# A change to a kernel

A Trainium2 kernel in raw Bass. Each change is traced through the code before it is run; then its result is given, and at the end why.

## The inputs

From the reference program:

~~~python
kernel_name = 'mk_gps_d1_gnn_r8_4bd44c'
~~~

The reference program's inputs, by name, type and shape:

~~~text
x: float32 [6250, 256]
src: int32 [206250]
dst: int32 [206250]
edge_type_16: int32 [206250]
L0_gnn_W_rel: float32 [16, 256, 256]
L0_gnn_W_self: float32 [256, 256]
L0_gnn_bias: float32 [256]
L0_mix_W_qkv: float32 [256, 768]
L0_mix_b_qkv: float32 [768]
L0_mix_W_out: float32 [256, 256]
L0_mix_b_out: float32 [256]
L0_ffn_sW1: float32 [256, 256]
L0_ffn_sb1: float32 [256]
L0_ffn_sW2: float32 [256, 128]
L0_ffn_sb2: float32 [128]
L0_ffn_sW3: float32 [128, 256]
L0_ffn_sb3: float32 [256]
L0_ffn_eW1: float32 [4, 256, 128]
L0_ffn_eb1: float32 [4, 128]
L0_ffn_eW2: float32 [4, 128, 64]
L0_ffn_eb2: float32 [4, 64]
L0_ffn_eW3: float32 [4, 64, 256]
L0_ffn_eb3: float32 [4, 256]
L0_ffn_gW: float32 [256, 4]
L0_ffn_gb: float32 [4]
~~~

## The kernel

This version passes the check below. Parts that the changes do not touch are left out, as marked.

~~~python
from contextlib import ExitStack
from math import ceil, floor, sqrt
import numpy as np
import concourse.bass as bass
from concourse import mybir
from concourse.alu_op_type import AluOpType as ALU
F32 = mybir.dt.float32
F16 = mybir.dt.float16
I32 = mybir.dt.int32
ACT = mybir.ActivationFunctionType
AX = mybir.AxisListType
P = 128
D = 256
H = D // P
R = 16
N = 6250
E = 206250
T = -(-N // P)
TAIL = N - (T - 1) * P
NP = T * P
GN = 128
GT = P // GN
NG = T * GT
PAIRS = GN * R
DEG = E / N
FWD, BWD = 18, 17
SHARED = FWD - 1
BLOCKS = FWD + BWD
CAP = BLOCKS * P
HALF = FWD * P
HALVES = 2 * T
MASKED = HALF - 5 * P
FAR = 2.0 ** 20
TB = GT * BLOCKS
BANK_N = 32
ROWS, ROW = 110, E // 110
FETCH = E // 75
EPAD = E + CAP
PADDST = 8191
PAD_EDGES = ceil((NP - N) * DEG)
SCALE = 64.0
EPS_LN, EPS_DIV, EPS_NORM = 1e-5, 1e-7, 1e-12
Z = 4.3
CH = 7
XBUFS = TBUFS = 4
NEB = -(-E // P)
RH = R // 4
REL_LOADS = H * R // RH
MS = 3
L1 = 1 + -(-(T - 1) // MS)
PS = 3
J2 = (T - L1) // 2
EX, EH1, EH2 = 4, 128, 64
BIAS = 4 * D + EX
POST_C = 16 + P * H + 1 + P
RB = 5
OH = 12
U_AT = 3
AHEAD = 8
MSLOT = TB // MS
TAIL_TB = TB - 4
PSLOT = 2 * TB // PS
PE_AT = ((0, 1, 3, 10, 12, 17), (0, 9, 10, 16, 18, 21), (0, 9, 10, 16, 18, 21))
ACT_AT = ((1, 2, 5, 5, 7, 8, 13), (2, 9, 11, 12, 13, 14, 19), (2, 9, 11, 12, 13, 14, 19))
DVE_AT = ((0, 2, 4, 6, 8, 10, 14, 18), (1, 4, 10, 11, 14, 16, 20, 22), (1, 4, 10, 11, 14, 16, 20, 22))
# ... lines 66 to 68 left out
def in_tail(t, b):
    return isinstance(t, int) and t == T - 1 and b >= TAIL_TB
def shared_got(four, place):
    return four * (16 * (4 * RB - 3)) + 16 * (RB if place < 0 else 2 * RB + (RB - 1) * place)
def reach(b):
    lo = floor(P * b / DEG - Z * sqrt((DEG - 1) * P * b / DEG) / DEG)
    hi = ceil(P * (b + 1) / DEG + Z * sqrt((DEG - 1) * P * (b + 1) / DEG) / DEG) + 1
    return max(lo, 0), min(hi, GN)
GP_FWD, GP_BWD = 0, FWD + 1
GP_HALF = GN // 8
def windows():
    out = [reach(b) for b in range(FWD)]
    for b in range(BWD):
        lo, hi = reach(BWD - 1 - b)
        out.append((GN - hi, GN - lo))
    for first, base in ((GP_FWD, 0), (GP_BWD, GN // 2)):
        for b in range(GP_HALF):
            n, (lo, hi) = base + 8 * (b // 2), out[first + b]
            out[first + b] = (min(lo, n), max(hi, n + 8))
    return out
WIN = windows()
W16_ACT_AT = (12, 14)
WMAX = max(hi - lo for lo, hi in WIN) * R
QUARTERS = GN // BANK_N
IN_QUARTER = [[b for b, (lo, hi) in enumerate(WIN) if lo < (q + 1) * BANK_N and hi > q * BANK_N]
              for q in range(QUARTERS)]
FIRST = [bs[0] for bs in IN_QUARTER]
LAST = [bs[-1] for bs in IN_QUARTER]
assert min(lo for lo, _ in WIN[TAIL_TB:]) >= TAIL and TB - RB < TAIL_TB
assert FIRST[2] > LAST[0] + 1 and FIRST[3] > LAST[1] + 1 and FIRST[0] == 0 and LAST[3] == TB - 1
def build(nc, x, src, dst, etype, w_rel, w_self, g_bias, w_qkv, b_qkv, w_out, b_out, s_w1, s_b1,
# ... lines 100 to 102 left out
    with ctx:
        def sb(name, shape, dt=F32):
            return ctx.enter_context(nc.sbuf_tensor(name, shape, dt))
        def sem(name):
            return ctx.enter_context(nc.semaphore(name))
        table = nc.dram_tensor("table", (NP, 2 * D), F16).ap()
        sums_t = nc.dram_tensor("sums_t", (2 * NG * PAIRS, 2 * D), F16).ap()
        sums_d = nc.dram_tensor("sums_d", (NG * PAIRS, D), F32).ap()
        xnt_d = nc.dram_tensor("xnt_d", (T, P, 2 * D), F16).ap()
        q2nt_d = nc.dram_tensor("q2nt_d", (T, P, D), F32).ap()
        u_d = nc.dram_tensor("u_d", (T, P, D), F32).ap()
        src_p = nc.dram_tensor("src_p", (EPAD,), I32).ap()
        dst_p = nc.dram_tensor("dst_p", (EPAD,), I32).ap()
        typ_p = nc.dram_tensor("typ_p", (EPAD,), I32).ap()
# ... lines 117 to 123 left out
        wr = sb("wr", [P, 3, H, R, D], F16)
        wown = sb("wown", [P, H, 2 * D])
        wvo = wown[:, :, 0:D]
        wkq16 = sb("wkq16", [P, 3, H, 2 * D], F16)
        wown16 = sb("wown16", [P, 3, H, 2 * D], F16)
        wkq = sb("wkq", [P, H, 2 * D])
        m1 = sb("m1", [P, H, D])
        sw1 = sb("sw1", [P, H, D])
        ew1 = sb("ew1", [P, H, EX, EH1])
        sw2 = sb("sw2", [P, H, P])
        ew2 = sb("ew2", [P, EX, EH2])
        sw3 = sb("sw3", [P, D])
        ew3 = sb("ew3", [P, H, D])
        gw = sb("gw", [P, H, EX])
        bias_row = sb("bias_row", [1, BIAS])
# ... lines 139 to 168 left out
        ring_f = ring[:, :, :].rearrange("p a b -> p (a b)").bitcast(F32)
        def chunk(flat, width):
            return flat.rearrange("p (a b) -> p a b", b=width)
        xc = [chunk(ring_f[:, j * CH * D:(j + 1) * CH * D], D) for j in range(XBUFS)]
        ring_h = ring[:, :, :].rearrange("p a b -> p (a b)")
        s_h, s_h2 = (own[:, :, :, :].rearrange("p a b c -> p (a b c)") for own in (s_hi, s_lo))
        work_h = work[:, 12:12 + CH, :].rearrange("p a b -> p (a b)").bitcast(F16)
        tabc = [chunk(own, 2 * D) for own in (ring_h[:, 2 * XBUFS * CH * D:2 * (XBUFS + 1) * CH * D],
                                              s_h[:, 0:2 * CH * D], s_h2[:, 0:2 * CH * D], work_h)]
        work_f = work[:, :, :].rearrange("p a b -> p (a b)")
        rows = work_f[0:ROWS, 0:ROW].bitcast(I32)
        steps = hot[:, :, :].rearrange("p a b -> p (a b)")[0:ROWS, 0:ROW]
        assert ROW <= 12 * D and (XBUFS + 1) * CH <= TB
        wr_f = wr[:, :, :, :, :].rearrange("p a b c d -> p (a b c d)").bitcast(F32)
        src_w, dst_w, typ_w, srcf_w = (wr_f[0:HALVES, j * FETCH:(j + 1) * FETCH] for j in range(4))
        src_g, dst_g, typ_g = (own[:, 0:HALF].bitcast(I32) for own in (src_w, dst_w, typ_w))
# ... lines 185 to 217 left out
        banks = [ctx.enter_context(nc.psum_tensor(f"bank{i}", [P, 512], F32)) for i in range(8)]
        GB = banks[4]
        B5, B6, B7 = banks[5:8]
        names = """search_in consts_in x_in0 x_in1 x_in2 x_in3 weights_in mixing_in bias_in rel_in0 rel_in1 pad_made edges_pad
            rows_in next_in tail_in order_done ln_done ln_scaled sd_ready xn_ready hi_ready lo_ready tab_out0 tab_out1 tab_out2 tab_out3 rf_ready rf_wide
            row_ready row_got start_ready spans_ready places_made edges_got edges_kf srcf_ready turned turned_k turned_s prep_dve
            prep_act rel_lo mixw_pe idx_ready keys_ready hot_ready blocks_used hi_done lo_done w_done xg_in
# ... lines 225 to 231 left out
        x_in, tab_out, rel_in = ([s[f"{n}{buf}"] for buf in range(k)]
                                 for n, k in (("x_in", XBUFS), ("tab_out", TBUFS), ("rel_in", 2)))
        got = [sem(f"got{i}") for i in range(TB // RB)]
        block = ctx.enter_context(nc.Block())
        def chunk_rows(c):
            return slice(c * CH * P, (c + 1) * CH * P)
        def turned_part(k):
            return [(o, (4 * k, min(4, n - 4 * k))) for o, n in enumerate((FWD, BWD))]
        NC_P = T // CH
        STORES = [len(range(buf, NC_P, TBUFS)) for buf in range(TBUFS)]
        LAST_P, LAST_J = divmod(N - (NC_P - 1) * CH * P, CH)
        SPRAY = LAST_P // 16 * 16
        LAST_X = (NC_P - 1) % XBUFS
        assert HALF <= FETCH and ROW <= FETCH and E % FETCH == 0 and E - BWD * P + PAD_EDGES > E - FETCH
        assert NC_P == 7 and T % CH == 0 and 96 <= SPRAY < LAST_P < P and LAST_J
        ENDING = BWD * P - PAD_EDGES
        @block.sync
        def _(sp):
            sp.dma_start(ident[:, :], c_ident).then_inc(s["search_in"], 16)
            sp.dma_start(group_c[:, :], c_group).then_inc(s["search_in"], 16)
            sp.dma_start(rows, dst.rearrange("(r c) -> r c", c=ROW)).then_inc(s["rows_in"], 16)
            def ln_in(c):
                own, first = xc[c % XBUFS], c * CH * P
                if c < NC_P - 1:
                    sp.dma_start(own, x[first:first + CH * P, :].rearrange("(p j) d -> p j d", j=CH))\
                      .then_inc(x_in[c % XBUFS], 16)
                    return
                sp.wait_ge(s["pad_made"], 1)
                for p0, p1 in ((0, SPRAY), (SPRAY, LAST_P)):
                    sp.dma_start(own[p0:p1, :, :], x[first + p0 * CH:first + p1 * CH, :]
                                 .rearrange("(p j) d -> p j d", j=CH)).then_inc(x_in[c % XBUFS], 16)
                sp.dma_start(own[LAST_P:LAST_P + 1, 0:LAST_J, :],
                             x[first + LAST_P * CH:N, :].rearrange("(p j) d -> p j d", p=1))\
                  .then_inc(x_in[c % XBUFS], 16)
            def ln_out(c):
                sp.wait_ge(s["lo_ready"], c + 1)
                if c + XBUFS < NC_P:
                    ln_in(c + XBUFS)
                sp.dma_start(table[c * CH * P:(c + 1) * CH * P, :].rearrange("(p j) d -> p j d", j=CH),
                             tabc[c % TBUFS]).then_inc(tab_out[c % TBUFS], 16)
            ln_in(0)
            ln_in(1)
            ln_in(2)
            ln_in(3)
            for c in range(NC_P):
                ln_out(c)
            sp.dma_start(post_c[:, :], c_post).then_inc(s["consts_in"], 16)
            def rel_load(k):
                h, r0 = k * RH // R, k * RH % R
                if k >= 2:
                    sp.wait_ge(s["rel_lo"], k - 1)
                sp.dma_start(wstage[k % 2], w_rel[r0:r0 + RH, h * P:(h + 1) * P, :].rearrange("r p c -> p r c"))\
                  .then_inc(rel_in[k % 2], 16)
            sp.wait_ge(s["order_done"], 1)
            sp.dma_start(wq_s, w_qkv.rearrange("(h p) c -> p h c", p=P)).then_inc(s["mixing_in"], 16)
            sp.dma_start(wo_s, w_out.rearrange("(h p) c -> p h c", p=P)).then_inc(s["mixing_in"], 16)
            sp.dma_start(wown[:, :, D:2 * D], w_self.rearrange("(h p) c -> p h c", p=P))\
              .then_inc(s["mixing_in"], 16)
            sp.wait_ge(tab_out[TBUFS - 1], STORES[TBUFS - 1] * 16)
            rel_load(0)
            rel_load(1)
            def m_load(m):
                if not isinstance(m, int) or m:
                    sp.wait_ge(s["m_xn"], m)
                sp.dma_start(tab_m, table[bass.ds(m * P, P), :]).then_inc(s["m_in"], 16)
            def m_store(m):
                sp.wait_ge(s["m_xnt"], m + 1)
                sp.dma_start(xnt_d[bass.ds(m, 1), :, :].rearrange("o p d -> (o p) d"), xnt_m)\
                  .then_inc(s["m_xnt_out"], 16)
            def m_store_q(m):
                sp.wait_ge(s["m_qtc"], m + 1)
                sp.dma_start(q2nt_d[bass.ds(m, 1), :, :].rearrange("o p d -> (o p) d"), q2nt)\
                  .then_inc(s["m_q_out"], 16)
            def g_load(t, m_now):
                sp.wait_ge(s["m_xnt_out"], m_now * 16)
                if not isinstance(t, int) or t:
                    sp.wait_ge(s["u_ready"], t)
                sp.dma_start(xnt_g[:, :, :, :].rearrange("p w h n -> p (w h n)"),
                             xnt_d[bass.ds(t, 1), :, :].rearrange("o p d -> (o p) d"))\
                  .then_inc(s["xg_in"], 16)
                if isinstance(t, int) and t == T - 1:
                    sp.dma_start(x_g[0:TAIL, :], x[(T - 1) * P:N, :]).then_inc(s["xg_in"], 16)
                else:
                    sp.dma_start(x_g[:, :], x[bass.ds(t * P, P), :]).then_inc(s["xg_in"], 16)
            def g_store(t):
                sp.wait_ge(s["u_ready"], t + 1)
                sp.dma_start(u_d[bass.ds(t, 1), :, :].rearrange("o p d -> (o p) d"), u_g[:, :])\
                  .then_inc(s["u_out"], 16)
            for dram, tile in ((s_w1, sw1), (s_w2, sw2), (g_w, gw)):
                sp.dma_start(tile[:, :, :], dram.rearrange("(h p) c -> p h c", p=P))\
                  .then_inc(s["weights_in"], 16)
            for k in range(2, REL_LOADS):
                rel_load(k)
            for h in range(H):
                sp.dma_start(ew1[:, h, :, :], e_w1[:, h * P:(h + 1) * P, :].rearrange("e p c -> p e c"))\
                  .then_inc(s["weights_in"], 16)
            sp.dma_start(ew2[:, :, :], e_w2.rearrange("e p c -> p e c")).then_inc(s["weights_in"], 16)
            sp.dma_start(sw3[:, :], s_w3).then_inc(s["weights_in"], 16)
            sp.dma_start(ew3[:, :, :], e_w3.rearrange("e p c -> (e p) c").rearrange("(h q) c -> q h c", h=H))\
              .then_inc(s["weights_in"], 16)
            sp.wait_ge(s["mix_dve"], 1)
            for k in range(3):
# ... lines 334 to 362 left out
            def p_load(p, stored):
                if not isinstance(p, int) or p:
                    sp.wait_ge(s["p_x1"], p)
                sp.dma_start(q2nt_p, q2nt_d[bass.ds(p, 1), :, :].rearrange("o p d -> (o p) d"))\
                  .then_inc(s["p_in"], 16)
                if isinstance(p, int) and p == T - 1:
                    return
                sp.wait_ge(s["u_out"], stored * 16)
                sp.dma_start(u_p, u_d[bass.ds(p, 1), :, :].rearrange("o p d -> (o p) d"))\
                  .then_inc(s["p_in"], 16)
            def p_store(p):
                sp.wait_ge(s["p_out"], p + 1)
                if isinstance(p, int) and p == T - 1:
                    sp.dma_start(out[(T - 1) * P:N, :], o_p[0:TAIL, :]).then_inc(s["out_done"], 16)
                else:
                    sp.dma_start(out[bass.ds(p * P, P), :], o_p).then_inc(s["out_done"], 16)
# ... lines 379 to 401 left out
                sp.wait_ge(tab_out[buf], STORES[buf] * 16)
        @block.gpsimd
        def _(pool):
            pool.memset(ones[:, :], 1.0).then_inc(s["idx_ready"], 1)
            pool.memset(zeros[:, :], 0.0).then_inc(s["idx_ready"], 1)
            pool.memset(hot_v[:, :], 1.0).then_inc(s["idx_ready"], 1)
            pool.memset(idx_t[:, NG:NG + GT, :], 0)
# ... lines 409 to 413 left out
            pool.iota(iota16[:, :], [[1, PAIRS]], base=0, channel_multiplier=0,
                      allow_small_or_imprecise_dtypes=True).then_inc(s["consts_in"], 1)
            def ln_pool(c):
                own = tabc[c % TBUFS]
                pool.wait_ge(s["hi_ready"], c + 1)
                pool.tensor_tensor(own[:, :, D:2 * D], xc[c % XBUFS], own[:, :, 0:D], ALU.subtract)\
                    .then_inc(s["lo_ready"], 1)
            pool.wait_ge(s["row_ready"], 1)
            pool.indirect_dma_start(srcf_g[:, 0:ROW].bitcast(I32), None,
                                    dst.rearrange("(r c) -> r c", c=ROW),
                                    bass.IndirectOffsetOnAxis(ap=ei[0:HALVES, 0:1], axis=0),
                                    bounds_check=ROWS - 1, oob_is_err=False).then_inc(s["row_got"], 16)
            ln_pool(0)
            pool.wait_ge(s["tail_in"], 6 * 16)
            pool.wait_ge(s["start_ready"], 1)
            for full, own in ((dst, dst_w), (src, src_w), (etype, typ_w)):
                pool.indirect_dma_start(own.bitcast(I32), None, full.rearrange("(r c) -> r c", c=FETCH),
                                        bass.IndirectOffsetOnAxis(ap=ei[0:HALVES, 1:2], axis=1),
                                        bounds_check=E - FETCH, oob_is_err=False).then_inc(s["edges_got"], 16)
            for c in range(1, NC_P):
                ln_pool(c)
                if c == LAST_X:
                    pool.wait_ge(s["lo_ready"], c + 1)
                    pool.memset(xc[c][96:P, :, :], 0.0).then_inc(s["pad_made"], 1)
                    pool.wait_ge(s["pad_made"], 1)
            pool.wait_ge(s["turned_s"], 5)
            for buf in range(TBUFS):
                pool.wait_ge(tab_out[buf], STORES[buf] * 16)
            def indices(t, parity):
                pool.tensor_copy(idx_now[:, parity, :],
                                 idx_t[:, bass.ds(GT * t, GT), :].rearrange("p g b -> p (g b)"))\
                    .then_inc(s["idx_ready"], 1)
# ... lines 446 to 467 left out
            def gather_all(own):
                indices(0, 0)
                gather(0, 0, own)
                with pool.Fori(0, T // 4 - 1) as k:
                    for place in range(4):
                        gather(4 * k + (1 + place), 1 - place % 2, own, k, place)
                for place in range(4):
                    gather(T - 4 + place, 1 - place % 2, own, T // 4 - 1, place)
# ... lines 476 to 479 left out
            with pool.If(general > 0):
                for k, (full, own) in enumerate(((dst_p, dst), (src_p, src), (typ_p, etype))):
                    pool.dma_start(full[0:E].rearrange("(r c) -> r c", c=ROW),
                                   own.rearrange("(r c) -> r c", c=ROW)).then_inc(s["edges_pad"], 16)
                    pool.dma_start(full[E:EPAD].rearrange("(r c) -> r c", c=P),
                                   c_pad[k, :].rearrange("(r c) -> r c", c=P)).then_inc(s["edges_pad"], 16)
                pool.wait_ge(s["edges_pad"], 96)
                with pool.Fori(0, NG * PAIRS // (2 * P)) as k:
                    pool.dma_start(sums_d[bass.ds(k * (2 * P), 2 * P), :].rearrange("(p a) d -> p (a d)", a=2),
# ... lines 489 to 532 left out
        def _(act):
# ... lines 534 to 543 left out
            act.wait_ge(s["sd_ready"], 1)
            def ln_sd(c):
                act.wait_ge(s["ln_done"], c + 1)
                act.activation(rstd[:, c % 2, :], mv[:, c % 2, :, 1], ACT.Sqrt, bias=eps_ln[:, 0:1])\
                    .then_inc(s["sd_ready"], 1)
            def ln_hi(c):
                own = xc[c % XBUFS]
                act.wait_ge(s["ln_scaled"], c + 1)
                for j in range(CH):
                    ins = act.activation(own[:, j, :], own[:, j, :], ACT.Identity, bias=nbias[:, c % 2, j:j + 1],
                                         scale=rstd[:, c % 2, j:j + 1])
                ins.then_inc(s["xn_ready"], 1)
                act.wait_ge(s["xn_ready"], c + 1)
                if c >= TBUFS:
                    act.wait_ge(tab_out[c % TBUFS], c // TBUFS * 16)
                act.activation(tabc[c % TBUFS][:, :, 0:D], xc[c % XBUFS], ACT.Copy).then_inc(s["hi_ready"], 1)
            ln_sd(0)
            ln_sd(1)
            ln_hi(0)
            for row, tile in ((b_qkv[D:2 * D], bias_row[0:1, 0:D]), (b_qkv[0:D], bias_row[0:1, D:2 * D]),
                              (b_out, bias_row[0:1, 2 * D:3 * D]), (g_bias, bias_row[0:1, 3 * D:4 * D]),
                              (g_b, bias_row[0:1, 4 * D:BIAS]), (s_b3, b3[EX:EX + 1, :])):
                act.dma_start(tile, row.rearrange("(a c) -> a c", a=1)).then_inc(s["bias_in"], 16)
            act.dma_start(b3[0:EX, :], e_b3).then_inc(s["bias_in"], 16)
            ln_sd(2)
            ln_hi(1)
            ln_sd(3)
            ln_hi(2)
# ... lines 572 to 574 left out
            act.wait_ge(s["edges_got"], 48)
            act.activation(srcf_g, src_g, ACT.Copy).then_inc(s["srcf_ready"], 1)
            ln_hi(NC_P - 1)
            for k in range(5):
# ... lines 579 to 584 left out
            with nc.allow_non_contiguous_dma(reason="biases as columns"):
                for col, tile in ((s_b1.rearrange("(h p) -> p h", p=P), b1_col[:, 0:H]),
# ... lines 587 to 589 left out
                                  (b_qkv[2 * D:3 * D].rearrange("(h p) -> p h", p=P), bv_col[:, :])):
                    act.dma_start(tile, col).then_inc(s["bias_in"], 16)
            act.wait_ge(s["turned_k"], 5)
            for k in range(REL_LOADS):
# ... lines 594 to 599 left out
            def hi_part(t, q):
                n0 = q * BANK_N
                last_b = min(LAST[q], TAIL_TB - 1) if in_tail(t, LAST[q]) else LAST[q]
                act.wait_ge(s["blocks_used"], t * TB + last_b + 1)
                if q == 0 and (not isinstance(t, int) or t):
                    act.wait_ge(s["w_done"], t)
                for h in range(H):
                    act.activation(s_hi[:, h, :, n0:n0 + BANK_N],
                                   banks[2 * (q % 2) + h][:, :].rearrange("p (n r) -> p r n", r=R),
                                   ACT.Copy, scale=1.0 / SCALE).then_inc(s["hi_done"], 1)
            def m_act(m, step):
                later = not isinstance(m, int) or m > 0
                if step == "xt":
                    act.wait_ge(s["m_turned"], m + 1)
                    if later:
                        act.wait_ge(s["m_xnt_out"], m * 16)
                    act.activation(xnt_m[:, 0:D], B7[:, 0:D], ACT.Copy, scale=1.0 / SCALE).then_inc(s["m_xh"], 1)
                elif step == "sq":
                    act.wait_ge(s["m_k"], m + 1)
# ... lines 619 to 630 left out
                else:
                    act.wait_ge(s["m_qt"], m + 1)
                    if later:
                        act.wait_ge(s["m_q_out"], m * 16)
                    act.activation(q2nt, B7[:, D:2 * D], ACT.Copy).then_inc(s["m_qtc"], 1)
            M_AT = {1: "xt", 3: "sq", 7: "k4", 10: "qt"}
            def w16_act(k):
                own, parts = ((wkq, wkq16), (wown, wown16))[k]
                act.wait_ge(s["w16_ready"], k + 1)
                act.activation(parts[:, 0, :, :], own[:, :, :], ACT.Copy, scale=SCALE)\
                    .then_inc(s["w16_hi"], 1)
                act.activation(parts[:, 2, :, :], own[:, :, :], ACT.Copy).then_inc(s["w16_hi"], 1)
            def g_and_m(t, ms, weights=False):
                for b in range(TB):
                    if weights and b in W16_ACT_AT:
                        w16_act(W16_ACT_AT.index(b))
                    if b < MS * MSLOT and b % MSLOT in M_AT and ms[b // MSLOT] is not None:
                        m_act(ms[b // MSLOT], M_AT[b % MSLOT])
                    if b in LAST:
                        hi_part(t, LAST.index(b))
# ... lines 651 to 656 left out
            def p_act(p, step):
# ... lines 658 to 661 left out
                elif step == "xt":
                    act.wait_ge(s["p_xt"], p + 1)
                    act.activation(xn2t, B6[:, 0:D], ACT.Copy).then_inc(s["p_xtc"], 1)
                elif step == "h1s":
                    act.wait_ge(s["p_h1s"], p + 1)
# ... lines 667 to 688 left out
            STEPS = ["sd", "xt", "exp", "h1s", "exp2", "h1e", "h2"]
            def g_and_p(t, half, p0, at=ACT_AT):
                for b in range(TB):
                    slot = half * TB + b
                    for k, a in enumerate(at[slot // PSLOT] if slot < PS * PSLOT else ()):
                        if slot % PSLOT == a:
                            p_act(p0 + slot // PSLOT, STEPS[k])
                    if b in LAST:
                        hi_part(t, LAST.index(b))
# ... lines 698 to 707 left out
        def _(dve):
            chain = {"n": 0}
            def link(ins):
                chain["n"] += 1
                ins.then_inc(s["dve_c"], 1)
                dve.wait_ge(s["dve_c"], chain["n"])
            ln_links = {"n": 0}
            def ln_link(ins):
                ln_links["n"] += 1
                ins.then_inc(s["dve_p"], 1)
            def ln_stats(c):
                own = xc[c % XBUFS]
                dve.wait_ge(x_in[c % XBUFS], (c // XBUFS + (3 if c == NC_P - 1 else 1)) * 16)
                for j in range(CH):
                    ln_link(dve.bn_stats(st[:, j, :], own[:, j, :]))
                dve.wait_ge(s["dve_p"], ln_links["n"])
                dve.memset(carrier[:, :], 0.0)
                for j in range(CH):
                    ln_link(dve.bn_aggr(mv[:, c % 2, j, :], st[:, j, :]))
                dve.wait_ge(s["dve_p"], ln_links["n"])
                dve.nop().then_inc(s["ln_done"], 1)
            def ln_scale(c):
                dve.wait_ge(s["sd_ready"], c + 2)
                ln_link(dve.reciprocal(rstd[:, c % 2, :], rstd[:, c % 2, :]))
                dve.wait_ge(s["dve_p"], ln_links["n"])
                dve.scalar_tensor_tensor(nbias[:, c % 2, :], mv[:, c % 2, :, 0], -1.0, rstd[:, c % 2, :], ALU.mult,
                                         ALU.mult).then_inc(s["ln_scaled"], 1)
# ... lines 735 to 738 left out
            dve.tensor_copy(rfb[:, :], rows[:, 0:1].to_broadcast([ROWS, HALVES])).then_inc(s["rf_ready"], 1)
            dve.wait_ge(s["search_in"], 32)
            dve.wait_ge(s["idx_ready"], 6)
            link(dve.tensor_scalar(is_bwd, first_col, float(T * GN), None, ALU.is_ge))
# ... lines 743 to 752 left out
            link(dve.tensor_scalar(ec[hv, 4:5], ec[hv, 3:4], -1.0, 0.0, ALU.add, ALU.max))
            dve.tensor_copy(ei[hv, 0:1], ec[hv, 4:5]).then_inc(s["row_ready"], 1)
            ln_stats(0)
            ln_stats(1)
            ln_scale(0)
            dve.wait_ge(s["row_got"], 16)
            row_f = srcf_g[:, 0:ROW]
            link(dve.tensor_scalar(row_f, row_f.bitcast(I32), anchor, None, ALU.is_lt, ALU.add,
                                   accum_out=ec[hv, 5:6]))
            link(dve.scalar_tensor_tensor(ec[hv, 6:7], ec[hv, 4:5], float(ROW), ec[hv, 5:6], ALU.mult, ALU.add))
            dve.tensor_scalar(ei[hv, 1:2], ec[hv, 6:7], shift, 0.0, ALU.add, ALU.max)\
                .then_inc(s["start_ready"], 1)
            ln_stats(2)
            ln_scale(1)
            ln_stats(3)
            ln_scale(2)
            fwd_lo, fwd_hi = group_c[hv, 0:FWD], group_c[hv, BLOCKS:BLOCKS + FWD]
            bwd_lo, bwd_hi = group_c[hv, FWD:BLOCKS], group_c[hv, BLOCKS + FWD:2 * BLOCKS]
            for j, (fwd, bwd, none) in enumerate(((fwd_lo, bwd_lo, -FAR), (fwd_hi, bwd_hi, FAR))):
                link(dve.tensor_tensor(win[hv, 2 + j, 0:BWD], bwd, fwd[:, 0:BWD], ALU.subtract))
                link(dve.scalar_tensor_tensor(win[hv, j, 0:BWD], win[hv, 2 + j, 0:BWD], is_bwd, fwd[:, 0:BWD],
                                              ALU.mult, ALU.add))
                link(dve.scalar_tensor_tensor(win[hv, j, BWD:FWD], is_bwd, none, fwd[:, BWD:FWD], ALU.mult, ALU.add))
            ln_stats(4)
            ln_scale(3)
            dve.wait_ge(s["next_in"], 16)
            link(dve.memset(steps[:, ROW - 1:ROW], 0.0))
            link(dve.tensor_tensor(steps[:, 0:ROW - 1], rows[:, 1:ROW], rows[:, 0:ROW - 1], ALU.subtract))
# ... lines 781 to 812 left out
            link(dve.tensor_tensor(bad[t4, 2:3], bad[t4, 2:3], same[:, 1:2], ALU.add))
            dve.wait_ge(s["places_made"], 1)
            link(dve.tensor_scalar(places[hv, :], places[hv, :], span, FAR, ALU.is_ge, ALU.mult))
            ln_stats(5)
            ln_scale(4)
            ln_stats(6)
            ln_scale(5)
            ln_scale(6)
            dve.wait_ge(s["edges_got"], 48)
            rel = dst_g.bitcast(F32)
            link(dve.tensor_scalar(rel, dst_g, base_node, None, ALU.subtract))
# ... lines 824 to 827 left out
            def swap_halves(own):
                left, right = own[:, BWD * P:BWD * P + P // 2], own[:, BWD * P + P // 2:HALF]
                link(dve.tensor_tensor(swap, right, left, ALU.subtract))
                link(dve.scalar_tensor_tensor(left, swap, turned_row, left, ALU.mult, ALU.add))
                link(dve.scalar_tensor_tensor(right, swap, straight_row, right, ALU.mult, ALU.add))
# ... lines 833 to 864 left out
            dve.wait_ge(s["prep_dve"], 2)
            dve.wait_ge(s["lo_ready"], NC_P)
            def weights_dve(step):
                if step < REL_LOADS:
                    h, r0 = step * RH // R, step * RH % R
                    dve.wait_ge(s["prep_act"], 2 * step + 2)
                    dve.scalar_tensor_tensor(wr[:, 1, h, r0:r0 + RH, :].rearrange("p r d -> p (r d)"),
                                             wstage[step % 2].rearrange("p r d -> p (r d)"), SCALE,
                                             wr[:, 0, h, r0:r0 + RH, :].rearrange("p r d -> p (r d)"),
                                             ALU.mult, ALU.subtract).then_inc(s["rel_lo"], 1)
                elif step < REL_LOADS + H:
                    h = step - REL_LOADS
                    dve.wait_ge(s["mixing_in"], 3 * 16)
                    for c, dest in ((0, wkq[:, h, D:2 * D]), (1, wkq[:, h, 0:D])):
                        link(dve.tensor_reduce(ec[:, 6:7], wq_s[:, h, c * D:(c + 1) * D], AX.X, ALU.add))
# ... lines 880 to 884 left out
                elif step == REL_LOADS + H:
                    dve.wait_ge(s["bias_in"], 12 * 16)
                    for row in (bias_row[0:1, 0:D], bias_row[0:1, D:2 * D]):
                        link(dve.tensor_reduce(ec[0:1, 6:7], row, AX.X, ALU.add))
# ... lines 889 to 906 left out
                else:
# ... lines 908 to 910 left out
                    dve.scalar_tensor_tensor(parts[:, 1, :, :].rearrange("p h c -> p (h c)"),
                                             own[:, :, :].rearrange("p h c -> p (h c)"), SCALE,
                                             parts[:, 0, :, :].rearrange("p h c -> p (h c)"),
                                             ALU.mult, ALU.subtract).then_inc(s["w16_lo"], 1)
            def keys(t, b0, b1, n):
                for g in range(b0 // BLOCKS, (b1 - 1) // BLOCKS + 1):
                    lo, hi = max(b0, g * BLOCKS), min(b1, (g + 1) * BLOCKS)
                    own = key_t[:, bass.ds(GT * t + g, 1), lo - g * BLOCKS:hi - g * BLOCKS]
                    ins = dve.tensor_copy(key_now[:, lo:hi], own.rearrange("p o b -> p (o b)"))
                ins.then_inc(s["keys_ready"], 1)
                dve.wait_ge(s["keys_ready"], n)
            def one_hot(t, b):
                lo, hi = WIN[b % BLOCKS]
                w = (hi - lo) * R
                if b >= OH:
                    dve.wait_ge(s["blocks_used"], t * TB + b - OH + 1)
                elif not isinstance(t, int) or t:
                    dve.wait_ge(s["blocks_used"], (t - 1) * TB + b + (TB - 1 - b) // OH * OH + 1)
                dve.tensor_scalar(hot[:, b % OH, 0:w], iota16[:, lo * R:hi * R], key_now[:, b:b + 1],
                                  hot_v[:, b % BLOCKS:b % BLOCKS + 1], ALU.is_equal, ALU.mult)\
                    .then_inc(s["hot_ready"], 1)
            def next_hot(t, b):
                if in_tail(t, b + AHEAD):
                    return
                if b == 0:
                    keys(t, AHEAD, TB, 2 * t + 2)
                if b == TB - AHEAD:
                    keys(t + 1, 0, AHEAD, 2 * t + 3)
                if b < TB - AHEAD:
                    one_hot(t, b + AHEAD)
                else:
                    one_hot(t + 1, b + AHEAD - TB)
            def lo_part(t, q):
                n0 = q * BANK_N
                for h in range(H):
                    dve.wait_ge(s["hi_done"], (QUARTERS * t + q) * H + h + 1)
                    dve.scalar_tensor_tensor(
                        s_lo[:, h, :, n0:n0 + BANK_N], s_hi[:, h, :, n0:n0 + BANK_N], -SCALE,
                        banks[2 * (q % 2) + h][:, :].rearrange("p (n r) -> p r n", r=R), ALU.mult, ALU.add)\
                        .then_inc(s["lo_done"], 1)
            def u_part(t):
                dve.wait_ge(s["w_done"], t + 1)
                if not isinstance(t, int) or t:
                    dve.wait_ge(s["u_out"], t * 16)
                dve.scalar_tensor_tensor(u_g[:, :], GB[:, D:2 * D], 0.0, x_g[:, :], ALU.max, ALU.add)\
                    .then_inc(s["u_half"], 1)
                dve.wait_ge(s["u_half"], t + 1)
                dve.tensor_tensor(u_g[:, :], u_g[:, :], GB[:, 0:D], ALU.add).then_inc(s["u_ready"], 1)
            NM = 6
# ... lines 960 to 962 left out
                def mlink(n, ins):
                    ins.then_inc(s["dve_m"], 1)
                    dve.wait_ge(s["dve_m"], m * NM + n)
# ... lines 966 to 997 left out
            M_AT = {1: "xt", 2: "xn", 4: "k", 9: "sum"}
            WEIGHTS_AT = [0, 1, 2, 3, 4, 5, 6, 7, 8, 9, 11, 12, 14, 15, 16]
            def g_and_m(t, ms, u_late=True, weights=False):
# ... lines 1001 to 1016 left out
                lo_part(t, QUARTERS - 1)
            dve.wait_ge(s["consts_in"], 17)
            general = dve.value_load(flag[0:1, 0:1])
            with dve.If(general > 0):
                with dve.Fori(0, NEB) as k:
                    NL = 6
                    def step(n, ins):
                        ins.then_inc(s["dve_g"], 1)
                        dve.wait_ge(s["dve_g"], k * NL + n)
# ... lines 1026 to 1044 left out
                with dve.Fori(0, NG * PAIRS // P) as k:
                    NR = 3
                    def step(n, ins):
                        ins.then_inc(s["dve_g"], 1)
                        dve.wait_ge(s["dve_g"], k * NR + (NEB * 6 + 1 + n))
# ... lines 1050 to 1058 left out
            for b in range(AHEAD):
                one_hot(0, b)
            dve.wait_ge(s["bias_in"], 12 * 16)
            dve.wait_ge(s["mixw_pe"], 1)
            link(dve.tensor_copy(wvt_s, B5[:, :].rearrange("p (a b) -> p a b", b=D)))
# ... lines 1064 to 1090 left out
            NPC = 16
            pchain = {"n": 0}
            def plink(p, ins):
                pchain["n"] += 1
                ins.then_inc(s["dve_c2"], 1)
                dve.wait_ge(s["dve_c2"], p * NPC + pchain["n"])
# ... lines 1097 to 1158 left out
            STEPS = ["x1", "xn2", "max", "gate", "gate2", "wt", "h2g", "out"]
            def g_and_p(t, half, p0, at=DVE_AT, u_late=True):
                for b in range(TB):
                    slot = half * TB + b
                    next_hot(t, b)
                    if b == U_AT and u_late:
                        u_part(t - 1)
                    for k, a in enumerate(at[slot // PSLOT] if slot < PS * PSLOT else ()):
                        if slot % PSLOT == a:
                            p_dve(p0 + slot // PSLOT, STEPS[k])
                    if b - 1 in LAST:
                        lo_part(t, LAST.index(b - 1))
                lo_part(t, QUARTERS - 1)
# ... lines 1172 to 1183 left out
        def _(pe):
            mm = nc.tensor.matmul
            pe.wait_ge(s["search_in"], 32)
            pe.wait_ge(s["rf_ready"], 1)
            mm(banks[0][0:HALVES, 0:ROWS], rfb[:, 0:HALVES], ident[0:ROWS, 0:ROWS], start=True, stop=True)\
# ... lines 1189 to 1196 left out
            def turn(k, source, bank):
                for j in range(min(4, FWD - 4 * k)):
                    b = 4 * k + j
                    last = nc.tensor.transpose(bank[:, j * P:j * P + HALVES], source[:, b * P:(b + 1) * P],
                                               ident[0:HALVES, 0:HALVES])
                last.then_inc(s["turned"], 1)
# ... lines 1203 to 1218 left out
            def weights_pe(step):
                if step == 0:
                    pe.wait_ge(s["mixing_in"], 3 * 16)
                    for hc in range(H):
                        for hr in range(H):
# ... lines 1224 to 1318 left out
            M_AT = {0: "xt", 2: "kq", 8: "sum", 10: "qt"}
            def g_and_m(t, ms, four, place, before=True, weights=False):
                for b in range(TB):
                    agg(t, b, four, place)
                    if before and b == 0:
                        relations(t - 1)
                    if weights and b == 18:
                        weights_pe(2)
                    if b < MS * MSLOT and b % MSLOT in M_AT and ms[b // MSLOT] is not None:
                        m_pe(ms[b // MSLOT], M_AT[b % MSLOT], b // MSLOT)
# ... lines 1329 to 1421 left out
            STEPS = ["mix", "xt", "l1", "wt", "l2", "l3"]
            def g_and_p(t, half, p0, four, place, at=PE_AT, before=True):
                for b in range(TB):
                    slot = half * TB + b
                    agg(t, b, four, place)
                    for k, a in enumerate(at[slot // PSLOT] if slot < PS * PSLOT else ()):
                        if slot % PSLOT == a:
                            p_pe(p0 + slot // PSLOT, STEPS[k])
                    if before and b == 0:
                        relations(t - 1)
# ... lines 1432 to 1444 left out
_INS = ["x", "src", "dst", "edge_type_16", "L0_gnn_W_rel", "L0_gnn_W_self", "L0_gnn_bias", "L0_mix_W_qkv",
# ... lines 1446 to 1448 left out
def consts():
    ident = np.eye(P, dtype=np.float32)
    iota = np.tile(np.arange(PAIRS, dtype=np.float16), (P, 1))
# ... lines 1452 to 1465 left out
def kernel(**inputs):
# ... lines 1467 to 1470 left out
    for name, a in [(n, inputs[n]) for n in _INS] + list(consts().items()):
        a = np.ascontiguousarray(a)
        arrays[name] = a
        args.append(nc.dram_tensor(name, a.shape, mybir.dt.from_np(a.dtype), kind="ExternalInput").ap())
    args.append(nc.dram_tensor("out", (N, D), F32, kind="ExternalOutput").ap())
# ... lines 1476 to 1479 left out
~~~

## The check

Each version is built for the chip and then run in the instruction-level simulator with its race detector on. The run must end, and the outputs must be finite and agree with the reference within bounds. A version can fail by a data race, a semaphore race, a deadlock, NaN or inf, wrong values, a read of memory that it has not written, or a refusal by the build. The simulator fills memory that was never written with NaN and refuses most reads of bytes that still belong to an earlier tile.

## Change 1, to the kernel above

~~~diff
--- before.py
+++ after.py
@@ -42,7 +42,7 @@
 EPS_LN, EPS_DIV, EPS_NORM = 1e-5, 1e-7, 1e-12
 Z = 4.3
 CH = 7
-XBUFS = TBUFS = 4
+XBUFS, TBUFS, RBUFS = 7, 4, 4
 NEB = -(-E // P)
 RH = R // 4
 REL_LOADS = H * R // RH
@@ -124,15 +124,16 @@
         wr = sb("wr", [P, 3, H, R, D], F16)
         wown = sb("wown", [P, H, 2 * D])
         wvo = wown[:, :, 0:D]
-        wkq16 = sb("wkq16", [P, 3, H, 2 * D], F16)
-        wown16 = sb("wown16", [P, 3, H, 2 * D], F16)
-        wkq = sb("wkq", [P, H, 2 * D])
-        m1 = sb("m1", [P, H, D])
-        sw1 = sb("sw1", [P, H, D])
+        late = sb("late", [P, (XBUFS - RBUFS) * CH * D])
+        wkq16 = late[:, 0:6 * D].bitcast(F16).rearrange("p (w h c) -> p w h c", w=3, h=H)
+        wown16 = late[:, 6 * D:12 * D].bitcast(F16).rearrange("p (w h c) -> p w h c", w=3, h=H)
+        wkq = late[:, 12 * D:16 * D].rearrange("p (h c) -> p h c", h=H)
+        m1 = late[:, 16 * D:18 * D].rearrange("p (h c) -> p h c", h=H)
+        sw1 = late[:, 18 * D:20 * D].rearrange("p (h c) -> p h c", h=H)
+        sw3 = late[:, 20 * D:21 * D]
         ew1 = sb("ew1", [P, H, EX, EH1])
         sw2 = sb("sw2", [P, H, P])
         ew2 = sb("ew2", [P, EX, EH2])
-        sw3 = sb("sw3", [P, D])
         ew3 = sb("ew3", [P, H, D])
         gw = sb("gw", [P, H, EX])
         bias_row = sb("bias_row", [1, BIAS])
@@ -169,16 +170,17 @@
         ring_f = ring[:, :, :].rearrange("p a b -> p (a b)").bitcast(F32)
         def chunk(flat, width):
             return flat.rearrange("p (a b) -> p a b", b=width)
-        xc = [chunk(ring_f[:, j * CH * D:(j + 1) * CH * D], D) for j in range(XBUFS)]
+        xc = [chunk(ring_f[:, j * CH * D:(j + 1) * CH * D], D) for j in range(RBUFS)] + \
+             [chunk(late[:, j * CH * D:(j + 1) * CH * D], D) for j in range(XBUFS - RBUFS)]
         ring_h = ring[:, :, :].rearrange("p a b -> p (a b)")
         s_h, s_h2 = (own[:, :, :, :].rearrange("p a b c -> p (a b c)") for own in (s_hi, s_lo))
         work_h = work[:, 12:12 + CH, :].rearrange("p a b -> p (a b)").bitcast(F16)
-        tabc = [chunk(own, 2 * D) for own in (ring_h[:, 2 * XBUFS * CH * D:2 * (XBUFS + 1) * CH * D],
+        tabc = [chunk(own, 2 * D) for own in (ring_h[:, 2 * RBUFS * CH * D:2 * (RBUFS + 1) * CH * D],
                                               s_h[:, 0:2 * CH * D], s_h2[:, 0:2 * CH * D], work_h)]
         work_f = work[:, :, :].rearrange("p a b -> p (a b)")
         rows = work_f[0:ROWS, 0:ROW].bitcast(I32)
         steps = hot[:, :, :].rearrange("p a b -> p (a b)")[0:ROWS, 0:ROW]
-        assert ROW <= 12 * D and (XBUFS + 1) * CH <= TB
+        assert ROW <= 12 * D and (RBUFS + 1) * CH <= TB
         wr_f = wr[:, :, :, :, :].rearrange("p a b c d -> p (a b c d)").bitcast(F32)
         src_w, dst_w, typ_w, srcf_w = (wr_f[0:HALVES, j * FETCH:(j + 1) * FETCH] for j in range(4))
         src_g, dst_g, typ_g = (own[:, 0:HALF].bitcast(I32) for own in (src_w, dst_w, typ_w))
@@ -218,7 +220,7 @@
         banks = [ctx.enter_context(nc.psum_tensor(f"bank{i}", [P, 512], F32)) for i in range(8)]
         GB = banks[4]
         B5, B6, B7 = banks[5:8]
-        names = """search_in consts_in x_in0 x_in1 x_in2 x_in3 weights_in mixing_in bias_in rel_in0 rel_in1 pad_made edges_pad
+        names = """search_in consts_in x_in0 x_in1 x_in2 x_in3 x_in4 x_in5 x_in6 weights_in mixing_in bias_in rel_in0 rel_in1 pad_made edges_pad
             rows_in next_in tail_in order_done ln_done ln_scaled sd_ready xn_ready hi_ready lo_ready tab_out0 tab_out1 tab_out2 tab_out3 rf_ready rf_wide
             row_ready row_got start_ready spans_ready places_made edges_got edges_kf srcf_ready turned turned_k turned_s prep_dve
             prep_act rel_lo mixw_pe idx_ready keys_ready hot_ready blocks_used hi_done lo_done w_done xg_in
@@ -241,9 +243,8 @@
         STORES = [len(range(buf, NC_P, TBUFS)) for buf in range(TBUFS)]
         LAST_P, LAST_J = divmod(N - (NC_P - 1) * CH * P, CH)
         SPRAY = LAST_P // 16 * 16
-        LAST_X = (NC_P - 1) % XBUFS
         assert HALF <= FETCH and ROW <= FETCH and E % FETCH == 0 and E - BWD * P + PAD_EDGES > E - FETCH
-        assert NC_P == 7 and T % CH == 0 and 96 <= SPRAY < LAST_P < P and LAST_J
+        assert NC_P == XBUFS == 7 and T % CH == 0 and 96 <= SPRAY < LAST_P < P and LAST_J
         ENDING = BWD * P - PAD_EDGES
         @block.sync
         def _(sp):
@@ -251,28 +252,24 @@
             sp.dma_start(group_c[:, :], c_group).then_inc(s["search_in"], 16)
             sp.dma_start(rows, dst.rearrange("(r c) -> r c", c=ROW)).then_inc(s["rows_in"], 16)
             def ln_in(c):
-                own, first = xc[c % XBUFS], c * CH * P
+                own, first = xc[c], c * CH * P
                 if c < NC_P - 1:
                     sp.dma_start(own, x[first:first + CH * P, :].rearrange("(p j) d -> p j d", j=CH))\
-                      .then_inc(x_in[c % XBUFS], 16)
+                      .then_inc(x_in[c], 16)
                     return
                 sp.wait_ge(s["pad_made"], 1)
                 for p0, p1 in ((0, SPRAY), (SPRAY, LAST_P)):
                     sp.dma_start(own[p0:p1, :, :], x[first + p0 * CH:first + p1 * CH, :]
-                                 .rearrange("(p j) d -> p j d", j=CH)).then_inc(x_in[c % XBUFS], 16)
+                                 .rearrange("(p j) d -> p j d", j=CH)).then_inc(x_in[c], 16)
                 sp.dma_start(own[LAST_P:LAST_P + 1, 0:LAST_J, :],
                              x[first + LAST_P * CH:N, :].rearrange("(p j) d -> p j d", p=1))\
-                  .then_inc(x_in[c % XBUFS], 16)
+                  .then_inc(x_in[c], 16)
             def ln_out(c):
                 sp.wait_ge(s["lo_ready"], c + 1)
-                if c + XBUFS < NC_P:
-                    ln_in(c + XBUFS)
                 sp.dma_start(table[c * CH * P:(c + 1) * CH * P, :].rearrange("(p j) d -> p j d", j=CH),
                              tabc[c % TBUFS]).then_inc(tab_out[c % TBUFS], 16)
-            ln_in(0)
-            ln_in(1)
-            ln_in(2)
-            ln_in(3)
+            for c in range(NC_P):
+                ln_in(c)
             for c in range(NC_P):
                 ln_out(c)
             sp.dma_start(post_c[:, :], c_post).then_inc(s["consts_in"], 16)
@@ -402,6 +399,8 @@
                 sp.wait_ge(tab_out[buf], STORES[buf] * 16)
         @block.gpsimd
         def _(pool):
+            pool.memset(xc[NC_P - 1][96:P, :, :], 0.0).then_inc(s["pad_made"], 1)
+            pool.wait_ge(s["pad_made"], 1)
             pool.memset(ones[:, :], 1.0).then_inc(s["idx_ready"], 1)
             pool.memset(zeros[:, :], 0.0).then_inc(s["idx_ready"], 1)
             pool.memset(hot_v[:, :], 1.0).then_inc(s["idx_ready"], 1)
@@ -416,26 +415,21 @@
             def ln_pool(c):
                 own = tabc[c % TBUFS]
                 pool.wait_ge(s["hi_ready"], c + 1)
-                pool.tensor_tensor(own[:, :, D:2 * D], xc[c % XBUFS], own[:, :, 0:D], ALU.subtract)\
+                pool.tensor_tensor(own[:, :, D:2 * D], xc[c], own[:, :, 0:D], ALU.subtract)\
                     .then_inc(s["lo_ready"], 1)
             pool.wait_ge(s["row_ready"], 1)
             pool.indirect_dma_start(srcf_g[:, 0:ROW].bitcast(I32), None,
                                     dst.rearrange("(r c) -> r c", c=ROW),
                                     bass.IndirectOffsetOnAxis(ap=ei[0:HALVES, 0:1], axis=0),
                                     bounds_check=ROWS - 1, oob_is_err=False).then_inc(s["row_got"], 16)
-            ln_pool(0)
             pool.wait_ge(s["tail_in"], 6 * 16)
             pool.wait_ge(s["start_ready"], 1)
             for full, own in ((dst, dst_w), (src, src_w), (etype, typ_w)):
                 pool.indirect_dma_start(own.bitcast(I32), None, full.rearrange("(r c) -> r c", c=FETCH),
                                         bass.IndirectOffsetOnAxis(ap=ei[0:HALVES, 1:2], axis=1),
                                         bounds_check=E - FETCH, oob_is_err=False).then_inc(s["edges_got"], 16)
-            for c in range(1, NC_P):
+            for c in range(NC_P):
                 ln_pool(c)
-                if c == LAST_X:
-                    pool.wait_ge(s["lo_ready"], c + 1)
-                    pool.memset(xc[c][96:P, :, :], 0.0).then_inc(s["pad_made"], 1)
-                    pool.wait_ge(s["pad_made"], 1)
             pool.wait_ge(s["turned_s"], 5)
             for buf in range(TBUFS):
                 pool.wait_ge(tab_out[buf], STORES[buf] * 16)
@@ -547,7 +541,7 @@
                 act.activation(rstd[:, c % 2, :], mv[:, c % 2, :, 1], ACT.Sqrt, bias=eps_ln[:, 0:1])\
                     .then_inc(s["sd_ready"], 1)
             def ln_hi(c):
-                own = xc[c % XBUFS]
+                own = xc[c]
                 act.wait_ge(s["ln_scaled"], c + 1)
                 for j in range(CH):
                     ins = act.activation(own[:, j, :], own[:, j, :], ACT.Identity, bias=nbias[:, c % 2, j:j + 1],
@@ -556,16 +550,16 @@
                 act.wait_ge(s["xn_ready"], c + 1)
                 if c >= TBUFS:
                     act.wait_ge(tab_out[c % TBUFS], c // TBUFS * 16)
-                act.activation(tabc[c % TBUFS][:, :, 0:D], xc[c % XBUFS], ACT.Copy).then_inc(s["hi_ready"], 1)
+                act.activation(tabc[c % TBUFS][:, :, 0:D], xc[c], ACT.Copy).then_inc(s["hi_ready"], 1)
             ln_sd(0)
             ln_sd(1)
             ln_hi(0)
+            ln_sd(2)
             for row, tile in ((b_qkv[D:2 * D], bias_row[0:1, 0:D]), (b_qkv[0:D], bias_row[0:1, D:2 * D]),
                               (b_out, bias_row[0:1, 2 * D:3 * D]), (g_bias, bias_row[0:1, 3 * D:4 * D]),
                               (g_b, bias_row[0:1, 4 * D:BIAS]), (s_b3, b3[EX:EX + 1, :])):
                 act.dma_start(tile, row.rearrange("(a c) -> a c", a=1)).then_inc(s["bias_in"], 16)
             act.dma_start(b3[0:EX, :], e_b3).then_inc(s["bias_in"], 16)
-            ln_sd(2)
             ln_hi(1)
             ln_sd(3)
             ln_hi(2)
@@ -716,8 +710,8 @@
                 ln_links["n"] += 1
                 ins.then_inc(s["dve_p"], 1)
             def ln_stats(c):
-                own = xc[c % XBUFS]
-                dve.wait_ge(x_in[c % XBUFS], (c // XBUFS + (3 if c == NC_P - 1 else 1)) * 16)
+                own = xc[c]
+                dve.wait_ge(x_in[c], (3 if c == NC_P - 1 else 1) * 16)
                 for j in range(CH):
                     ln_link(dve.bn_stats(st[:, j, :], own[:, j, :]))
                 dve.wait_ge(s["dve_p"], ln_links["n"])
@@ -753,8 +747,9 @@
             link(dve.tensor_scalar(ec[hv, 4:5], ec[hv, 3:4], -1.0, 0.0, ALU.add, ALU.max))
             dve.tensor_copy(ei[hv, 0:1], ec[hv, 4:5]).then_inc(s["row_ready"], 1)
             ln_stats(0)
+            ln_scale(0)
             ln_stats(1)
-            ln_scale(0)
+            ln_scale(1)
             dve.wait_ge(s["row_got"], 16)
             row_f = srcf_g[:, 0:ROW]
             link(dve.tensor_scalar(row_f, row_f.bitcast(I32), anchor, None, ALU.is_lt, ALU.add,
@@ -763,9 +758,10 @@
             dve.tensor_scalar(ei[hv, 1:2], ec[hv, 6:7], shift, 0.0, ALU.add, ALU.max)\
                 .then_inc(s["start_ready"], 1)
             ln_stats(2)
-            ln_scale(1)
-            ln_stats(3)
-            ln_scale(2)
+            for c in range(3, NC_P):
+                ln_stats(c)
+                ln_scale(c - 1)
+            ln_scale(NC_P - 1)
             fwd_lo, fwd_hi = group_c[hv, 0:FWD], group_c[hv, BLOCKS:BLOCKS + FWD]
             bwd_lo, bwd_hi = group_c[hv, FWD:BLOCKS], group_c[hv, BLOCKS + FWD:2 * BLOCKS]
             for j, (fwd, bwd, none) in enumerate(((fwd_lo, bwd_lo, -FAR), (fwd_hi, bwd_hi, FAR))):
@@ -773,8 +769,6 @@
                 link(dve.scalar_tensor_tensor(win[hv, j, 0:BWD], win[hv, 2 + j, 0:BWD], is_bwd, fwd[:, 0:BWD],
                                               ALU.mult, ALU.add))
                 link(dve.scalar_tensor_tensor(win[hv, j, BWD:FWD], is_bwd, none, fwd[:, BWD:FWD], ALU.mult, ALU.add))
-            ln_stats(4)
-            ln_scale(3)
             dve.wait_ge(s["next_in"], 16)
             link(dve.memset(steps[:, ROW - 1:ROW], 0.0))
             link(dve.tensor_tensor(steps[:, 0:ROW - 1], rows[:, 1:ROW], rows[:, 0:ROW - 1], ALU.subtract))
@@ -813,11 +807,6 @@
             link(dve.tensor_tensor(bad[t4, 2:3], bad[t4, 2:3], same[:, 1:2], ALU.add))
             dve.wait_ge(s["places_made"], 1)
             link(dve.tensor_scalar(places[hv, :], places[hv, :], span, FAR, ALU.is_ge, ALU.mult))
-            ln_stats(5)
-            ln_scale(4)
-            ln_stats(6)
-            ln_scale(5)
-            ln_scale(6)
             dve.wait_ge(s["edges_got"], 48)
             rel = dst_g.bitcast(F32)
             link(dve.tensor_scalar(rel, dst_g, base_node, None, ALU.subtract))
~~~

### Trace

1. Diff in order.
 - Constants: `XBUFS` 4 to 7, `TBUFS` stays 4, new `RBUFS` 4.
 - SBUF: one tensor `late`, [128, 21·D] F32, replaces `wkq16`, `wown16`, `wkq`, `m1`, `sw1`, `sw3`, which become views.
 - `xc[0..3]` stay in `ring`, `xc[4..6]` lie in `late`; `tabc[0]` now uses `RBUFS`, so its address does not move.
 - Semaphores `x_in4` to `x_in6` added; `LAST_X` removed.
 - SP: seven loads up front, none inside `ln_out`.
 - Pool: pad memset goes first; `ln_pool(0)` goes behind the edge fetches.
 - ACT: `ln_sd(2)` goes ahead of the bias DMAs.
 - DVE: new wait counts; all `ln_stats`/`ln_scale` calls now precede the `win` work.

2. Shapes and space. D is 256. `late` holds 3·7·256 = 5376 floats = 21·D. `wkq16` takes 6·D floats, or 12·D halves = 3·2·2D, correct; `wown16` likewise to 12·D, `wkq` 4·D to 16·D, `m1` to 18·D, `sw1` to 20·D, `sw3` to 21·D. Bytes added: 21504. Removed: 6144+6144+4096+2048+2048+1024 = 21504. Growth is nil. The views use slicing, `bitcast` and `rearrange` as `work_h` and `chunk` do, and every later dimension is a step inside a partition, which the Trainium skill's SBUF page requires.

3. First writes into `xc[4..6]`. SP loads chunks 4 and 5 with no wait into memory that nothing printed has used before. Chunk 6 waits `pad_made` ≥ 1, incremented by `pool.memset(xc[NC_P - 1][96:P, :, :], 0.0)`, Pool's first instruction, which waits on nothing. No cycle there. N − 5376 = 874 = 124·7 + 6, so LAST_P = 124, LAST_J = 6, SPRAY = 112. The DMAs cover rows 0–111, 112–123 and six columns of row 124; the memset covers the rest of 124–127. No byte that `bn_stats` reads is unwritten.

4. Wait counts. Each `x_in[c]` is used once: 16 for c = 0..5, and 48 for c = 6 from three DMAs. DVE waits for the full 16 or 48, so partial DMA increments cannot satisfy it early. The old 64 on `x_in2` was 16 + 48, consistent. The tuple builds names `x_in0`..`x_in6` and all seven are in `names`.

5. Can a weight be written into `late` while a chunk lives there? `sw1` (late 18D..20D) and `sw3` (20D..21D) lie in `xc[6]`, 14D..21D. SP issues their DMAs after the `ln_out` loop, whose last trip waits `lo_ready` ≥ 7. That is the completion of `ln_pool(6)`, which waited `hi_ready` 7, itself after both ACT passes over `xc[6]` and, through `ln_scaled`, after DVE's statistics. Earlier chunks are covered too: `ln_pool(4)` and `ln_pool(5)` have their own increments, and a value of 7 needs all seven. The table stores read `tabc`, never `late`, so outstanding stores do not matter. Closed for these two.

6. `wkq` (12D..16D) spans `xc[5]` and `xc[6]`. It is written in `weights_dve`, which follows `dve.wait_ge(s["lo_ready"], NC_P)`. `wkq16` and `wown16` get parts 0 and 2 from `w16_act`, behind `w16_ready`, and part 1 from DVE in `weights_dve`. The writer of `m1` is in lines left out; nothing printed writes it earlier. Can a reader meet normalized x in place of weights? The weights' semaphores (`weights_in`, `w16_hi`, `w16_lo`) keep their counts, so the writer still precedes the reader.

7. Does the new DVE order deadlock? By hand: `ln_stats(0)` gives `ln_done` 1; `ln_scale(0)` waits `sd_ready` 2, and ACT's `ln_sd(0)` needs only `ln_done` 1. `ln_stats(1)`, `ln_scale(1)`: `sd_ready` 3 from `ln_sd(1)`, which ACT runs before `ln_hi(0)`. Then `row_got` 16 (Pool, after `row_ready`), then `start_ready`. `ln_stats(2)` gives `ln_done` 3; ACT has done `ln_hi(0)` and runs `ln_sd(2)`, `sd_ready` 4. In the loop, c = 3: `ln_stats(3)`, `ln_scale(2)`; c = 4: `ln_stats(4)`, `ln_scale(3)` with `sd_ready` 5, from `ln_sd(3)` after `ln_hi(1)`.

8. The late trips depend on Pool. `ln_scale(6)` waits `sd_ready` 8. Lines 572–574, left out, must hold the `ln_sd` and `ln_hi` calls for the middle chunks. If `ln_sd(6)` follows `ln_hi(4)`, it needs `tab_out[0]` ≥ 16, hence `ln_out(0)`, `lo_ready` 1, `ln_pool(0)`. Pool reaches that after `tail_in` 96 and `start_ready`. DVE gave `start_ready` before `ln_stats(2)`, so it is not behind the blocked wait. The `tail_in` issuers are not printed; they were already ahead of `ln_pool(1)`, and no printed line ties them to the `win` or ordering work now delayed. SP reaches `ln_out(0)` without `order_done`, which it waits for only after all seven stores. The chain moves. ACT's `edges_got` 48 precedes `ln_hi(6)` and is now earlier on Pool than any `ln_pool`.

9. Two-deep statistics buffers. `ln_stats(c)` rewrites `mv[:, c % 2]` after `ln_scale(c-2)` has waited for `ln_sd(c-2)`: for c = 4, `ln_scale(2)` ran in trip 3; for c = 6, `ln_scale(4)` in trip 5. `ln_sd(2)` rewrites `rstd[:, 0]` after `ln_hi(0)` waited `xn_ready` 1, so its scale and bias reads are over. `ln_scale(2)` then rewrites `nbias[:, 0]` behind `sd_ready` 4, ordered after the same wait. `ln_scale(6)` directly after `ln_scale(5)` uses the other parity. The counters behind `dve_p` and `dve_c` advance in traced order, so moved calls renumber themselves.

10. Table buffers. `ln_hi(4)` to `ln_hi(6)` reuse `tabc[0..2]` behind `tab_out[c % 4]` ≥ 16: one store each by then, and the next store of the same slot cannot start until its own `lo_ready`. `tabc[3]` is `work[:, 12:19]`; `rows` needs 1875 of the first 12·D = 3072 floats, and `steps` lies in `hot`, so writing chunk 3 before the search finishes destroys nothing printed.

11. Removed waits. Pool's old `lo_ready` wait before the memset protected the reused `xc[2]`; `xc[6]` is now fresh, so that hazard is gone. The removed `ln_in(c + XBUFS)` had followed `lo_ready` for the same reason. The bias DMAs now start after `ln_done` 3, and the printed waits for `bias_in` come later on DVE.

12. No fault is found. The riskiest new access is the SP load of `sw1` and `sw3` over `xc[6]`, closed by `sp.wait_ge(s["lo_ready"], c + 1)` at c = 6; the DVE writes of `wkq` are closed by `dve.wait_ge(s["lo_ready"], NC_P)`. The remaining doubt is in unprinted lines: the issuers of `tail_in` and the first writer of `m1`. The forecast is a pass.

Verdict before the run: it passes the check (chance of passing: 86 in 100).

### Result

The version passed the check. It also gave the right result on a Trainium2 chip.

## Why change 1 passed

A near version failed with a data race:

~~~text
RaceCondition: Serialization hazard (Pool instruction with Q7 core 0 writing SBUF partitions 96-111 then Pool instruction with Q7 core 6 writing SBUF partitions 96-111): the earlier instruction is Pool instruction #5 and engine Pool is only synchronized with Pool instructions through #4 when the current instruction issues; two Q7 cores both reading, or both writing, the same 16 SBUF partitions at the same time can corrupt data and hang the Pool engine (seen on trn2 hardware). Make the Pool engine wait for the earlier instruction's completion before it issues the current one.
Earlier instruction:
[cut]
~~~

From that version to this one:

~~~diff
--- before.py
+++ after.py
@@ -401,4 +401,5 @@
         def _(pool):
             pool.memset(xc[NC_P - 1][96:P, :, :], 0.0).then_inc(s["pad_made"], 1)
+            pool.wait_ge(s["pad_made"], 1)
             pool.memset(ones[:, :], 1.0).then_inc(s["idx_ready"], 1)
             pool.memset(zeros[:, :], 0.0).then_inc(s["idx_ready"], 1)
~~~

The place that most easily breaks is the new head of the Pool queue. `pool.memset(xc[NC_P - 1][96:P, :, :], 0.0)` starts at partition 96, and a Pool compute operand counts its Q7 cores from its start partition, so core 0 writes partitions 96-111. The next instruction, `pool.memset(ones[:, :], 1.0)`, is followed by others of the same kind on tiles that likely start at partition 0, where core 6 writes 96-111.

Two cores writing the same 16 partitions at once is the hazard the message states, although the bytes differ. `pool.wait_ge(s["pad_made"], 1)` directly after the pad memset makes Pool wait for its completion before the next instruction issues.

The near version differs by that one line only. Its message names core 0 writing 96-111, then core 6 writing 96-111, with Pool synchronized only through the instruction before the earlier one. The earlier instruction is the pad memset; the later is likely the `ones` memset, since the message is cut before naming it. The rule comes from the message; the GPSIMD page supports it only in part, saying that consecutive Pool instructions are no barrier between cores.

The other risk, weights written over chunks in `late`, is held by `sp.wait_ge(s["lo_ready"], c + 1)` and `dve.wait_ge(s["lo_ready"], NC_P)`.

The trace in hindsight. The forecast was right. Steps 5 and 6 decided the aliasing of `late`, and steps 7 and 8 the order of waits. The riskiest line was missed: step 3 takes the memset only as initialisation and never sets its start at 96 against the following Pool instructions.

Step 11 is incomplete, not false: "xc[6] is now fresh, so that hazard is gone" holds for the old `lo_ready` wait before the memset. The removed block had two waits; the one after the memset, `pool.wait_ge(s["pad_made"], 1)`, guarded the Q7 cores, and that hazard remains and is met by the same wait moved to the head.

Step 12 misplaces the risk in "The riskiest new access is the SP load": the near run shows that the pad memset races without its wait.

The pass settles the doubts on `tail_in` and `m1` for the runs made.

To carry over. When a Pool instruction with a nonzero start partition is moved, map its Q7 cores from that start and check that a completion wait or an explicit drain stands between it and each Pool instruction in which a different core touches the same 16 partitions in the same way, both reading or both writing.
